# A change to a kernel

A Trainium2 kernel in raw Bass. Each change is traced through the code before it is run; then its result is given, and at the end why.

## The inputs

From the reference program:

~~~python
kernel_name = 'mk_flamingo_gated_d4_seqx_r8_3a62a4'
~~~

The reference program's inputs, by name, type and shape:

~~~text
x: float32 [16, 128, 256]
ctx_2048: float32 [16, 128, 256]
mask_Bx1xSxS_fk0: float32 [16, 1, 128, 128]
mask_BxS2_ik0: int32 [16, 128]
g_xattn: float32 [4]
g_ffn: float32 [4]
L0_xattn_Wq: float32 [128, 128]
L0_xattn_bq: float32 [128]
L0_xattn_Wk: float32 [32, 128]
L0_xattn_bk: float32 [32]
L0_xattn_Wv: float32 [32, 128]
L0_xattn_bv: float32 [32]
L0_xattn_Wo: float32 [128, 128]
L0_xattn_bo: float32 [128]
L0_ffn_gate_w: float32 [8, 256]
L0_ffn_expert_fc1: float32 [8, 176, 256]
L0_ffn_expert_fc2: float32 [8, 176, 256]
L0_ffn_expert_proj: float32 [8, 256, 176]
L0_ffn_shared_fc1: float32 [704, 256]
L0_ffn_shared_fc2: float32 [704, 256]
L0_ffn_shared_proj: float32 [256, 704]
L0_ffn_shared_gate_w: float32 [1, 256]
L1_xattn_Wq: float32 [256, 256]
L1_xattn_Wk: float32 [256, 256]
L1_xattn_Wv: float32 [256, 256]
L1_xattn_Wo: float32 [256, 256]
L1_xattn_gate: float32 [1, 32, 1, 1]
L1_ffn_gate_up_proj: float32 [4, 256, 512]
L1_ffn_down_proj: float32 [4, 256, 256]
L2_xattn_Wq: float32 [256, 256]
L2_xattn_bq: float32 [256]
L2_xattn_Wk: float32 [256, 256]
L2_xattn_bk: float32 [256]
L2_xattn_Wv: float32 [256, 256]
L2_xattn_bv: float32 [256]
L2_xattn_Wo: float32 [256, 256]
L2_xattn_bo: float32 [256]
L2_xattn_ln_gamma: float32 [256]
L2_xattn_ln_beta: float32 [256]
L2_xattn_residual_scale: float32 []
L2_ffn_w_gate: float32 [832, 256]
L2_ffn_w_up: float32 [832, 256]
L2_ffn_w_down: float32 [256, 832]
L3_xattn_Wq: float32 [256, 2048]
L3_xattn_Wk: float32 [256, 512]
L3_xattn_Wv: float32 [256, 512]
L3_xattn_Wo: float32 [2048, 256]
L3_xattn_q_norm_w: float32 [128]
L3_xattn_k_norm_w: float32 [128]
L3_ffn_gate_w: float32 [64, 256]
L3_ffn_gate_up_proj: float32 [64, 256, 192]
L3_ffn_down_proj: float32 [64, 96, 256]
L3_ffn_shared_gate_w: float32 [192, 256]
L3_ffn_shared_up_w: float32 [192, 256]
L3_ffn_shared_down_w: float32 [256, 192]
~~~

## The kernel

This version passes the check below. Parts that the changes do not touch are left out, as marked.

~~~python
from contextlib import ExitStack
import numpy as np
import concourse.bass as bass
from concourse import mybir
F32 = mybir.dt.float32
BF16 = mybir.dt.bfloat16
U32 = mybir.dt.uint32
I32 = mybir.dt.int32
ALU = mybir.AluOpType
ACT = mybir.ActivationFunctionType
AXX = mybir.AxisListType.X
P = 128
NB = 16
S = 128
D = 256
KD = D // P
BANK = 512
BLK = 4
NBLK = NB // BLK
# ... lines 20 to 50 left out
    def up(self, by=1):
        self.total += by
        return self.sem, by
    def now(self):
        return self.sem, self.total
    def at(self, n):
        return self.sem, self.base + n
class Arena:
    def __init__(self, tensor, lo, hi):
        self.tensor, self.at, self.hi = tensor, lo, hi
# ... lines 61 to 72 left out
class Machine:
    def __init__(self, nc, A, out):
# ... lines 75 to 80 left out
        self.X = [self.x_all[:, b * D:(b + 1) * D] for b in range(NB)]
# ... lines 82 to 86 left out
        self.stats = [keep.f32(16) for _ in range(6)]
    def mark(self, name):
        if name not in self.marks:
            self.marks[name] = Mark(self.nc, name)
        mark = self.marks[name]
        mark.base = mark.total
        return mark
# ... lines 94 to 97 left out
def setup(m):
# ... lines 99 to 107 left out
    sp.dma_start(m.X[0], A["x"][0]).then_inc(*m.x_first.up(16))
    sp.dma_start(m.x_all[:, D:BLK * D].rearrange("p (b d) -> p b d", b=BLK - 1), A["x"][1:BLK].rearrange("b s d -> s b d")).then_inc(*m.x_in[0].up(16))
# ... lines 110 to 120 left out
def load_x_block(m, i):
    lo = i * BLK
    m.nc.sync.dma_start(m.x_all[:, lo * D:(lo + BLK) * D].rearrange("p (b d) -> p b d", b=BLK),
                        m.A["x"][lo:lo + BLK].rearrange("b s d -> s b d")).then_inc(*m.x_in[i].up(16))
def ln_stats(m, src, n, var_ready, ring=None):
    ring = ring or m.stats
    dve, chain, s = m.nc.vector, m.chain, ring[n % len(ring)]
    dve.bn_stats(s[:, 0:6], src).then_inc(*chain.up())
    dve.wait_ge(*chain.now())
    dve.bn_aggr(s[:, 6:8], s[:, 0:6]).then_inc(*chain.up())
    dve.wait_ge(*chain.now())
    dve.tensor_scalar(s[:, 8:9], s[:, 7:8], 1.0, EPS_LN, ALU.mult, ALU.add).then_inc(*var_ready.up())
def ln_root(m, n, var_ready, rstd_ready, ring=None):
    ring = ring or m.stats
    pool, s = m.nc.gpsimd, ring[n % len(ring)]
    pool.wait_ge(*var_ready.at(n + 1))
    pool.tensor_tensor(s[:, 8:9], s[:, 8:9], m.half_neg, ALU.pow).then_inc(*rstd_ready.up())
def ln_apply(m, src, dst, n, rstd_ready, ring=None):
    ring = ring or m.stats
    dve, s = m.nc.vector, ring[n % len(ring)]
    dve.wait_ge(*rstd_ready.at(n + 1))
    return dve.tensor_scalar(dst, src, s[:, 6:7], s[:, 8:9], ALU.subtract, ALU.mult)
# ... lines 143 to 170 left out
def l0_attention(m):
# ... lines 172 to 179 left out
    xn_t = [early.f32(T0) for _ in range(3)]
# ... lines 181 to 210 left out
    var_ready, rstd_ready, xn_ready = m.mark("var_ready"), m.mark("rstd_ready"), m.mark("xn_ready")
# ... lines 212 to 218 left out
    top_split, top_turned, top_kept = m.mark("sums_ready"), m.mark("sums_turned"), m.mark("xt_kept")
    valued, av_kept, av_turned, av_read = m.mark("valued"), m.mark("av_scaled"), m.mark("av_summed"), m.mark("av_read")
    out_turned, out_kept, projected, proj_read = m.mark("xn_turned"), m.mark("normed"), m.mark("projected"), m.mark("proj_read")
# ... lines 222 to 244 left out
    def pe_queries(b):
        if b >= 3:
            pe.wait_ge(*ctx_kept.at(b + 1))
        pe.wait_ge(*xn_ready.at(b + 1))
        pe.matmul(q_bank(b)[:, 0:T0], wq, xn_t[b % 3], start=True, stop=True)
        pe.matmul(q_bank(b)[:, T0:2 * T0], wqp, xn_t[b % 3], start=True, stop=True).then_inc(*q_made.up())
# ... lines 251 to 409 left out
    def dve_norm_stats(b):
        dve.wait_ge(*(m.x_in[b // BLK].at(16) if b else m.x_first_in))
        ln_stats(m, m.X[b], b, var_ready)
    def dve_norm(b):
        if b >= 3:
            dve.wait_ge(*q_made.at(b - 2))
        ln_apply(m, m.X[b], xn_t[b % 3], b, rstd_ready).then_inc(*xn_ready.up())
# ... lines 417 to 448 left out
    def dve_split_top(b):
# ... lines 450 to 456 left out
        dve.tensor_tensor(top_rest, top, hi, ALU.subtract).then_inc(*chain.up())
# ... lines 458 to 460 left out
        dve.tensor_tensor(lo, top_rest, mid, ALU.subtract).then_inc(*top_split.up())
# ... lines 462 to 475 left out
    def dve_program():
# ... lines 477 to 480 left out
        for b in range(3):
            dve_norm_stats(b)
        for b in range(3):
            dve_norm(b)
# ... lines 485 to 503 left out
        for u in range(LAST):
# ... lines 505 to 517 left out
            if b + 3 < NB:
                if i == 0:
                    dve_norm_stats(b + 3)
                if i == 2:
                    dve_norm(b + 3)
# ... lines 523 to 533 left out
            if u == LAST - 11:
                ffn.dve_norm_stats(0)
            if u == LAST - 9:
                ffn.dve_norm(0)
# ... lines 538 to 649 left out
    def pool_queries_rest(b):
        q_a, q_b, _, _ = rope_room(b)
        pool.wait_ge(*q_hi.at(b + 1))
        pool.tensor_tensor(q_b, q_a, qpart[b % 2][:, 0], ALU.subtract).then_inc(*q_rest.up())
    def pool_queries_lo(b):
        pool.wait_ge(*q_mid.at(b + 1))
        pool.tensor_tensor(qpart[b % 2][:, 2], rope_room(b)[1], qpart[b % 2][:, 1], ALU.subtract).then_inc(*q_lo.up())
    def pool_keys_rest(b):
        _, _, k_a, k_b = rope_room(b)
        pool.wait_ge(*k_hi.at(b + 1))
        pool.tensor_tensor(k_b[0:32], k_a[0:32], kpart[b % 2][:, 0], ALU.subtract).then_inc(*k_rest.up())
    def pool_keys_lo(b):
        pool.wait_ge(*k_mid.at(b + 1))
        pool.tensor_tensor(kpart[b % 2][:, 2], rope_room(b)[3][0:32], kpart[b % 2][:, 1], ALU.subtract).then_inc(*k_lo.up())
    def pool_add(b):
        pool.wait_ge(*proj_read.at(b + 1))
        pool.tensor_tensor(m.X[b], m.X[b], y_t[b % 2], ALU.add).then_inc(*x_done.up())
    def pool_clear_stack(i):
        pool.memset(q_raw[i], 0.0).then_inc(*stacks_cleared.up())
    def pool_program():
        for i in range(3):
            pool_clear_stack(i)
        for b in range(3):
            ln_root(m, b, var_ready, rstd_ready)
# ... lines 674 to 678 left out
        for u in range(LAST):
# ... lines 680 to 682 left out
            if b + 3 < NB:
                if i == 0:
                    ln_root(m, b + 3, var_ready, rstd_ready)
# ... lines 686 to 770 left out
def l0_ffn(m, ahead, room, wide):
# ... lines 772 to 776 left out
    xn = ahead.f32(BLK * D)
    xt_t = [split_cols(ahead.f32(KD * BANK), KD) for _ in range(2)]
    small = [ahead.f32(400) for _ in range(2)]
    cs_t = [ahead.bf16(BLK * 96) for _ in range(2)]
# ... lines 781 to 785 left out
    var_ready, rstd_ready, xn_ready = m.mark("f_var"), m.mark("f_rstd"), m.mark("xq_ready")
    xn_turned, xt_kept = m.mark("xq_turned"), m.mark("xq_kept")
# ... lines 788 to 798 left out
    def cuts(blk):
        r, at, got = small[blk % 2], 0, {}
        for name, n in (("logit", 9), ("prob", 8), ("top", 8), ("comb", 9), ("eq", 8), ("index", 8), ("mx", 1), ("sum", 1), ("tmp", 9), ("idx", 8)):
            got[name] = r[:, at:at + BLK * n]
            if name == "idx":
                got[name] = got[name].bitcast(U32)
            got[name] = got[name].rearrange("p (b n) -> p b n", b=BLK)
            at += BLK * n
        return got
    def bc8(a):
        return a.broadcast_to([P, BLK, E0])
    def pe_turn_x(blk, k):
        pe.wait_ge(*xn_ready.at(BLK * (blk + 1)))
        if k:
            pe.wait_ge(*xt_kept.at(2 * blk + 1))
        elif blk:
            pe.wait_ge(*ct_ready.at(blk))
        for i in range(BLK):
            last = pe.transpose(pro_bank[:, i * P:(i + 1) * P], xn[:, i * D + k * P:i * D + (k + 1) * P], m.ident)
        last.then_inc(*xn_turned.up())
    def pe_router(blk):
        pe.wait_ge(*xt_kept.at(2 * blk + 2))
        for i in range(BLK):
# ... lines 822 to 824 left out
    def pe_turn_combine(blk):
        pe.wait_ge(*cs_ready.at(blk + 1))
        pb = pro_bank.bitcast(BF16)[0:96, 0:BANK]
        for i in range(BLK):
            last = pe.transpose(pb[:, i * P:(i + 1) * P], cs_t[blk % 2][:, 96 * i:96 * i + 96], m.ident_bf)
        last.then_inc(*cs_turned.up())
    def pe_up(v):
        blk, f = divmod(v, NF0)
        M, fs = rows[f], slice(f * P, f * P + rows[f])
        if f == 0:
            pe.wait_ge(*xt_kept.at(2 * blk + 2))
# ... lines 836 to 842 left out
        blk, f = divmod(v, NF0)
# ... lines 844 to 848 left out
    def pe_down(v):
        blk, f = divmod(v, NF0)
# ... lines 851 to 856 left out
        for i in range(BLK):
# ... lines 858 to 879 left out
    def dve_norm_stats(blk):
        dve.wait_ge(*m.x_l0a.at(BLK * (blk + 1)))
        for i in range(BLK):
            ln_stats(m, m.X[blk * BLK + i], blk * BLK + i, var_ready)
    def dve_norm(blk):
        if blk:
            dve.wait_ge(*xn_turned.at(2 * blk))
        for i in range(BLK):
            n = blk * BLK + i
            ln_apply(m, m.X[n], xn[:, i * D:(i + 1) * D], n, rstd_ready).then_inc(*xn_ready.up())
    def dve_router_logits(blk):
        c, chain = cuts(blk), m.chain
        dve.wait_ge(*gate_made.at(blk + 1))
        dve.tensor_copy(c["logit"], pro_bank[:, 0:16 * BLK].rearrange("p (b n) -> p b n", b=BLK)[:, :, 0:9]).then_inc(*logits_read.up())
# ... lines 894 to 896 left out
        dve.tensor_tensor(c["prob"], c["logit"][:, :, 0:8], bc8(c["mx"]), ALU.subtract).then_inc(*gate_read.up())
    def dve_router_top(blk):
# ... lines 899 to 906 left out
        for i in range(BLK):
            dve.max(c["top"][:, i], c["prob"][:, i]).then_inc(*chain.up())
        dve.wait_ge(*chain.now())
        for i in range(BLK):
# ... lines 911 to 913 left out
    def dve_router_combine(blk):
# ... lines 915 to 917 left out
        iob = iota8.unsqueeze(1).broadcast_to([P, BLK, E0])
# ... lines 919 to 928 left out
    def dve_router_split(blk):
        c, chain = cuts(blk), m.chain
        c4 = cs_t[blk % 2].rearrange("p (b i w) -> p b i w", b=BLK, i=3)
# ... lines 932 to 936 left out
        dve.tensor_tensor(c["tmp"], c["comb"], c4[:, :, 0, 0:9], ALU.subtract).then_inc(*chain.up())
# ... lines 938 to 940 left out
        dve.tensor_tensor(c4[:, :, 2, 0:9], c["tmp"], c4[:, :, 1, 0:9], ALU.subtract).then_inc(*cs_ready.up())
# ... lines 942 to 948 left out
        M, h, th, up = rows[f], h_t[v % 3], th_t[v % 3], up_bank[v % 2]
# ... lines 950 to 958 left out
    def dve_add(blk):
        xs = m.x_all[:, blk * BLK * D:(blk + 1) * BLK * D]
# ... lines 961 to 969 left out
    def dve_program():
        for v in range(2, NV + 1):
# ... lines 972 to 976 left out
            if blk + 1 < NBLK:
                if f == 2:
                    dve_norm_stats(blk + 1)
                if f == 3:
                    dve_norm(blk + 1)
# ... lines 982 to 991 left out
    def act_keep_x(blk, k):
        act.wait_ge(*xn_turned.at(2 * blk + k + 1))
        if blk >= 2:
            act.wait_ge(*upped.at(NF0 * (blk - 1)))
        act.activation(xt_t[blk % 2][:, k], pro_bank, ACT.Copy).then_inc(*xt_kept.up())
# ... lines 997 to 1016 left out
    def pool_roots(blk):
        for n in range(blk * BLK, blk * BLK + BLK):
            ln_root(m, n, var_ready, rstd_ready)
    def pool_program():
        for blk in range(1, NBLK):
# ... lines 1022 to 1038 left out
    stage.dve_clear, stage.dve_norm_stats, stage.dve_norm, stage.dve_select_weights = dve_clear, dve_norm_stats, dve_norm, dve_select_weights
# ... lines 1040 to 1065 left out
def l1_attention(m):
# ... lines 1067 to 1103 left out
    var_ready, rstd_ready, xn_ready = m.mark("var_ready"), m.mark("rstd_ready"), m.mark("xn_ready")
    xn_turned, xt_kept = m.mark("xn_turned"), m.mark("xt_kept")
# ... lines 1106 to 1146 left out
    def pe_turn_x(pair):
        pe_take_pro(xt_kept, pair + 1)
        pe.wait_ge(*xn_ready.at(PAIR * (pair + 1)))
# ... lines 1150 to 1152 left out
        last.then_inc(*xn_turned.up())
    def pe_queries(pair):
        pe_take_pro(q_read, pair + 1)
        pe.wait_ge(*xt_kept.at(pair + 1))
# ... lines 1157 to 1233 left out
        for at, work in ((-26, pe_adapter_keys), (-24, pe_turn_x), (-22, pe_queries), (-16, pe_keys)):
# ... lines 1235 to 1237 left out
        for at, i, work in ((-4, 0, pe_turn_top), (-2, 0, pe_values), (4, 1, pe_turn_top), (7, 1, pe_values), (18, 0, pe_project_out), (29, 1, pe_project_out)):
# ... lines 1239 to 1276 left out
    def dve_norm_stats(pair):
        for i in range(PAIR):
            n = PAIR * pair + i
            ln_stats(m, m.X[n], n, var_ready)
    def dve_norm(pair):
        if pair:
            dve.wait_ge(*xn_turned.at(pair))
        for i in range(PAIR):
            n = PAIR * pair + i
            ln_apply(m, m.X[n], xn[:, i * D:(i + 1) * D], n, rstd_ready).then_inc(*xn_ready.up())
    def dve_rope(pair, made, cos, sin, bank_read, roped, parts_before):
# ... lines 1288 to 1297 left out
        dve.tensor_tensor(v2[0], v2[0], m2[0], ALU.subtract).then_inc(*roped.up())
# ... lines 1299 to 1326 left out
    def dve_split_top(b):
# ... lines 1328 to 1334 left out
        dve.tensor_tensor(top_rest, top, hi, ALU.subtract).then_inc(*chain.up())
# ... lines 1336 to 1338 left out
        dve.tensor_tensor(lo, top_rest, mid, ALU.subtract).then_inc(*top_split.up())
# ... lines 1340 to 1356 left out
    def dve_add(b):
        dve.wait_ge(*projected.at(b + 1))
        dve.scalar_tensor_tensor(m.X[b], pro_bank[:, 0:D], m.gates[:, 1:2], m.X[b], ALU.mult, ALU.add).then_inc(*x_done.up())
    def dve_pro_slot(g):
        for at, work in ((-28, dve_norm_stats), (-26, dve_norm), (-21, dve_rope_queries), (-15, dve_rope_keys)):
            pair = in_pair(g, at)
            if pair and not (pair == 1 and work is dve_norm_stats):
                work(pair)
        for at, i, work in ((-6, 0, dve_mask), (2, 1, dve_mask), (19, 0, dve_add), (30, 1, dve_add)):
# ... lines 1366 to 1368 left out
    def dve_program():
        dve.wait_ge(*m.x_l0f.at(NBLK))
        dve_norm_stats(0)
        dve_norm(0)
        dve_norm_stats(1)
# ... lines 1374 to 1405 left out
    def act_keep_x(pair):
        act.wait_ge(*xn_turned.at(pair + 1))
        if pair >= 2:
            act.wait_ge(*v_made.at(2 * pair - 2))
        act.activation(xt_t[pair % 2], split_cols(pro_bank, KD), ACT.Copy).then_inc(*xt_kept.up())
# ... lines 1411 to 1442 left out
        for at, work in ((-25, act_keep_adapter), (-23, act_keep_x)):
# ... lines 1444 to 1446 left out
        for i, at in enumerate((-24, -20, -14)):
# ... lines 1448 to 1453 left out
        for at, i, work in ((-3, 0, act_keep_top), (-1, 0, act_values), (5, 1, act_keep_top), (8, 1, act_values)):
# ... lines 1455 to 1476 left out
    def pool_rest(n):
        pool.wait_ge(*p_hi.at(n + 1))
        pool.tensor_tensor(tmp, val, split_cols(part_t[n % 2], 3)[:, 0], ALU.subtract).then_inc(*p_rest.up())
    def pool_lo(n):
        pool.wait_ge(*p_mid.at(n + 1))
        pool.tensor_tensor(split_cols(part_t[n % 2], 3)[:, 2], tmp, split_cols(part_t[n % 2], 3)[:, 1], ALU.subtract).then_inc(*p_lo.up())
# ... lines 1483 to 1493 left out
    def pool_roots(pair):
        for i in range(PAIR):
            ln_root(m, PAIR * pair + i, var_ready, rstd_ready)
# ... lines 1497 to 1500 left out
        for i, at in enumerate((-24, -20, -14)):
# ... lines 1502 to 1524 left out
        sp.dma_start(mask_t[b % 2], A["mask1"][b]).then_inc(*mask_in[b % 2].up(16))
    def sp_store_parts(pair, kind):
        n = 3 * pair + KINDS.index(kind)
        p5 = part_t[n % 2].rearrange("p (i c b n) -> p i c b n", i=3, c=KD, b=PAIR)
        sp.wait_ge(*p_lo.at(n + 1))
        for t in range(PAIR):
            for c in range(KD):
                dst = parts_dram[kind][pair * PAIR + t, :, c * P:(c + 1) * P, :].rearrange("i r t -> r i t")
                sp.dma_start(dst, p5[:, :, c, t, :]).then_inc(*parts_out[n % 2].up(16))
    def sp_load_stack(b, kind):
        n = 3 * (b // PAIR) + KINDS.index(kind)
        ring = 2 if kind == "k" else 3
        if b >= ring and kind == "k":
            sp.wait_ge(*scored.at(4 * (b - 2) + 4))
        elif b >= ring:
            sp.wait_ge(*turned.at(16 * (b - 3) + 16))
        else:
            sp.wait_ge(*stack_cleared.at(CLEARED[kind, b]))
        sp.wait_ge(*parts_out[n % 2].at(64 * (n // 2 + 1)))
        for part, cnt, at in TERMS:
            dst = stack_raw[kind][b % ring].bitcast(BF16)[HD1 * at:HD1 * (at + cnt)]
            if kind == "q":
                src = parts_dram[kind][b, part].rearrange("(d h) t -> d (h t)", d=HD1).unsqueeze(0).broadcast_to([cnt, HD1, H1 * S])
            else:
                src = parts_dram[kind][b, 0:cnt].rearrange("i (d h) t -> i d (h t)", d=HD1)
            sp.dma_start(dst, src).then_inc(*stack_in[kind][b % ring].up(16))
    def sp_send_top(b):
        sp.wait_ge(*top_kept.at(b + 1))
        for i in range(3):
            sp.dma_start(stack_raw["q"][b % 3].bitcast(BF16)[ONES_AT + i:ONES_AT + i + 1, :], top_row[b % 2][32 * i:32 * i + 32, :]).then_inc(*top_in[b % 3].up(16))
    def sp_program():
        sp.wait_ge(*m.x_l0f.at(NBLK))
        sp_mask(0)
        sp_mask(1)
        sp_store_parts(0, "a")
        sp_store_parts(0, "q")
        for kind in "aq":
            sp_load_stack(0, kind)
        sp_store_parts(0, "k")
        for p in range(-1, NPAIR):
            if p >= 0 and 2 * p + 2 < NB:
                sp_mask(2 * p + 2)
            if 2 * p + 2 < NB:
                sp_load_stack(2 * p + 2, "k")
            if p >= 0:
                sp_send_top(2 * p + 1)
            if 2 * p + 3 < NB:
                sp_load_stack(2 * p + 3, "a")
                sp_load_stack(2 * p + 3, "q")
            if p + 2 < NPAIR:
                sp_store_parts(p + 2, "a")
            if 2 * p + 3 < NB:
                if p >= 0:
                    sp_mask(2 * p + 3)
                sp_load_stack(2 * p + 3, "k")
            if p + 2 < NPAIR:
                sp_store_parts(p + 2, "q")
            if 2 * p + 2 < NB:
                sp_send_top(2 * p + 2)
            if 2 * p + 4 < NB:
                sp_load_stack(2 * p + 4, "a")
                sp_load_stack(2 * p + 4, "q")
            if p + 2 < NPAIR:
                sp_store_parts(p + 2, "k")
    sp_program()
    dve_program()
    pe_program()
    act_program()
    pool_program()
def l1_ffn(m):
    nc, A = m.nc, m.A
    pe, dve, act, pool, sp = nc.tensor, nc.vector, nc.scalar, nc.gpsimd, nc.sync
    w = m.l1_weights
    HALF = NB * S // E1 // 2
    HB = NB // 2
    NUP = 2 * E1 * KD
    mem = Arena(m.sbuf, WORK_AT, COLS)
    xn_t = [mem.f32(BLK * D) for _ in range(2)]
    xT = mem.f32(KD * NB * S).rearrange("p (k e n) -> p k e n", k=KD, e=E1)
    yT = split_cols(mem.f32(KD * NB * S), KD)
# ... lines 1605 to 1611 stand in the diff
    up_bank = [m.bank(i) for i in range(4)]
    down_bank = [m.bank(4), m.bank(5)]
    turn_bank = m.bank(6, 2)
    y_bank = [turn_bank, turn_bank, m.bank(0, 2), m.bank(2, 2)]
    def job(g):
# ... lines 1617 to 1623 stand in the diff
            for k in range(KD):
                last = pe.transpose(turn_bank[:, (k * BLK + i) * P:(k * BLK + i + 1) * P], xn_t[blk % 2][:, i * D + k * P:i * D + (k + 1) * P], m.ident)
        last.then_inc(*xn_turned.up())
    def pe_up(g):
        half, e, c = job(g)
        if g == 0 or g == NUP // 2:
            pe.wait_ge(*xt_kept.at(2 * half + 2))
        if g >= 4:
            pe.wait_ge(*gated.at(g - 3))
        for n in range(2):
            for k in range(KD):
                last = pe.matmul(up_bank[g % 4][:, n * HALF:(n + 1) * HALF], w.gu[:, e, k, n * D + c * P:n * D + (c + 1) * P], xT[:, k, e, half * HALF:(half + 1) * HALF],
                                 start=(k == 0), stop=(k == KD - 1))
        last.then_inc(*upped.up())
    def pe_down(d):
        e = d % E1
        pe.wait_ge(*gated.at(2 * d + 2))
        if d >= 2:
            pe.wait_ge(*y_kept.at(d - 1))
        for c in range(KD):
            for k in range(KD):
                last = pe.matmul(down_bank[d % 2][:, c * HALF:(c + 1) * HALF], w.down[:, e, k, c * P:(c + 1) * P], h_t[d % 2][:, k], start=(k == 0), stop=(k == KD - 1))
        last.then_inc(*downed.up())
    def pe_turn_y(blk):
        pe.wait_ge(*y_kept.at(E1 * (blk // 2 + 1)))
        if blk == 1:
            pe.wait_ge(*x_done.at(1))
        for i in range(BLK):
            for k in range(KD):
                last = pe.transpose(y_bank[blk][:, (i * KD + k) * P:(i * KD + k + 1) * P], yT[:, k, (blk * BLK + i) * P:(blk * BLK + i + 1) * P], m.ident)
        last.then_inc(*y_turned.up())
    def pe_program():
        pe_turn_x(0)
        pe_turn_x(1)
        for g in range(NUP + 2):
            if g < NUP:
                pe_up(g)
            if g >= 3 and g % 2:
                pe_down((g - 3) // 2)
            if g == 5:
                pe_turn_x(2)
            if g == 7:
                pe_turn_x(3)
            if g == 12:
                pe_turn_y(0)
            if g == 14:
# ... lines 1670 to 1685 stand in the diff
        th, up = th_t[g % 3], up_bank[g % 4]
        dve.wait_ge(*tanhed.at(g + 1))
        dve.scalar_tensor_tensor(th, th, 1.0, up[:, 0:HALF], ALU.add, ALU.mult).then_inc(*silued.up())
        dve.wait_ge(*silued.at(g + 1))
        if d >= 2:
            dve.wait_ge(*downed.at(d - 1))
        dve.scalar_tensor_tensor(h_t[d % 2][:, c], th, 0.5, up[:, HALF:2 * HALF], ALU.mult, ALU.mult).then_inc(*gated.up())
    def dve_add(blk):
        xs = m.x_all[:, blk * BLK * D:(blk + 1) * BLK * D]
        dve.wait_ge(*y_turned.at(blk + 1))
# ... lines 1696 to 1710 stand in the diff
                dve_add(1)
        for blk in range(2, NBLK):
            dve_add(blk)
    def act_keep_x(blk):
        act.wait_ge(*xn_turned.at(blk + 1))
        dst = xT[:, :, :, blk * P:(blk + 1) * P].rearrange("p k e n -> p k n e")
        act.activation(dst, turn_bank.rearrange("p (k n e) -> p k n e", k=KD, e=E1), ACT.Copy).then_inc(*xt_kept.up())
    def act_tanh(g):
        act.wait_ge(*upped.at(g + 1))
        if g >= 3:
            act.wait_ge(*gated.at(g - 2))
        act.activation(th_t[g % 3], up_bank[g % 4][:, 0:HALF], ACT.Tanh, scale=0.5).then_inc(*tanhed.up())
    def act_keep_y(d):
        half, e = divmod(d, E1)
        act.wait_ge(*downed.at(d + 1))
        dst = yT[:, :, half * NB * S // 2:(half + 1) * NB * S // 2].rearrange("p k (n e) -> p k n e", e=E1)[:, :, :, e]
        act.activation(dst, split_cols(down_bank[d % 2], KD), ACT.Copy).then_inc(*y_kept.up())
    def act_program():
        act_keep_x(0)
        act_keep_x(1)
        for g in range(NUP + 2):
            if g < NUP:
                act_tanh(g)
            if g >= 3 and g % 2:
                act_keep_y((g - 3) // 2)
            if g == 5:
# ... lines 1737 to 1746 stand in the diff
    sp_program()
    dve_program()
    pe_program()
    act_program()
    pool_program()
class L2Weights:
    def __init__(self, m):
        self.m, mem = m, Arena(m.sbuf, A_AT, B_AT)
        self.wq, self.wk, self.wv = (split_cols(mem.f32(KD * D), KD) for _ in range(3))
        self.wo = split_cols(mem.f32(KD * D), KD)
        self.bq, self.bk, self.bv = mem.f32(KD), mem.f32(KD), mem.f32(KD)
        self.bo, self.gamma, self.beta = (mem.f32(D) for _ in range(3))
        self.rs = mem.f32(1)
        self.att, self.attb = mem.f32(NB), mem.f32(NB)
        self.mask = mem.f32(NB).bitcast(I32)
        self.raw_at = mem.at
        self.raw = [split_cols(mem.f32(KD * F2), KD) for _ in range(2)] + [split_cols(mem.f32(NF2 * D), NF2)]
        self.raw_end = mem.at
        self.q = [split_cols(mem.bf16(KD * F2), KD) for _ in range(2)] + [split_cols(mem.bf16(NF2 * D), NF2)]
        self.loaded = m.mark("l2_weights_loaded")
    def load(self):
        A, sp, loaded = self.m.A, self.m.nc.sync, self.loaded
        for dst, name in ((self.wq, "l2_wqT"), (self.wk, "l2_wkT"), (self.wv, "l2_wvT"), (self.raw[0], "l2_wgT"), (self.raw[1], "l2_wuT")):
            sp.dma_start(dst, chunks_of(A[name])).then_inc(*loaded.up(16))
        full = F2 // P
        sp.dma_start(self.raw[2][:, 0:full], chunks_of(A["l2_wdT"][0:full * P], full)).then_inc(*loaded.up(16))
        sp.dma_start(self.raw[2][0:F2 - full * P, full], A["l2_wdT"][full * P:]).then_inc(*loaded.up(16))
        sp.dma_start(self.wo, chunks_of(A["l2_wo_rows"])).then_inc(*loaded.up(16))
        for dst, name in ((self.bq, "l2_bq"), (self.bk, "l2_bk"), (self.bv, "l2_bv")):
            sp.dma_start(dst, A[name]).then_inc(*loaded.up(16))
        for n, dst in enumerate((self.bo, self.gamma, self.beta)):
            sp.dma_start(dst, A["l2_rows"][n:n + 1].broadcast_to([P, D])).then_inc(*loaded.up(16))
        sp.dma_start(self.rs, A["l2_rs"].broadcast_to([P, 1])).then_inc(*loaded.up(16))
        sp.dma_start(self.mask, A["mask2T"]).then_inc(*loaded.up(16))
class L3Weights:
    PIECES = 5
    def __init__(self, m):
        self.m, mem = m, Arena(m.sbuf, B_AT, WORK_AT)
        self.wq = split_cols(mem.f32(KD * H3 * HD3), KD)
        self.wk, self.wv = (split_cols(mem.f32(KD * G3 * HD3), KD) for _ in range(2))
        self.wo = split_cols(mem.f32(H3 * D), H3)
        self.w = mem.f32(4)
        self.loaded = m.mark("l3_weights_loaded")
    def load_piece(self, i):
        A, sp, loaded = self.m.A, self.m.nc.sync, self.loaded
        if i < 2:
            sp.dma_start(self.wq[:, i], chunks_of(A["l3_wq"])[:, i]).then_inc(*loaded.up(16))
        elif i == 2:
            sp.dma_start(self.wk, chunks_of(A["l3_wk"])).then_inc(*loaded.up(16))
            sp.dma_start(self.wv, chunks_of(A["l3_wv"])).then_inc(*loaded.up(16))
            sp.dma_start(self.w[:, 0:2], A["l3_qkw"]).then_inc(*loaded.up(16))
        else:
            lo = 8 * (i - 3)
            sp.dma_start(self.wo[:, lo:lo + 8], chunks_of(A["l3_wo"], H3)[:, lo:lo + 8]).then_inc(*loaded.up(16))
def layer_2(m):
    nc, A = m.nc, m.A
    pe, dve, act, pool, sp = nc.tensor, nc.vector, nc.scalar, nc.gpsimd, nc.sync
    w = m.l2_weights
    N = N2
    mem, raw = Arena(m.sbuf, WORK_AT, COLS), Arena(m.sbuf, w.raw_at, w.raw_end)
    xn = mem.f32(PAIR * D)
    xt_t = [split_cols(mem.f32(KD * N), KD) for _ in range(2)]
    val_t = [mem.f32(2 * KD * N) for _ in range(2)]
    part_t = [mem.bf16(3 * KD * N) for _ in range(2)]
    d_t = [mem.f32(8 * P) for _ in range(4)]
    turn_t = [mem.f32(D + P + 8) for _ in range(2)]
    stack = {n: [mem.bf16(H2 * S) for _ in range(2)] for n in "kq"}
    v_t = [mem.f32(H2 * 32) for _ in range(3)]
    attn_t = [mem.f32(2 * P) for _ in range(2)]
    y_t = [mem.f32(D + 16) for _ in range(2)]
    ones, minus_round, row = mem.f32(P), mem.f32(1), mem.f32(D, 1)
    wsum, wscale = mem.f32(16), mem.f32(16)
    n_t = [mem.f32(D) for _ in range(2)]
    xq_t = [split_cols(mem.bf16(D), KD) for _ in range(2)]
    s_t = [mem.f32(16) for _ in range(3)]
    th_t, h_t = ([raw.f32(F2) for _ in range(2)] for _ in range(2))
    ht_t = [raw.bf16(NF2 * P) for _ in range(2)]
    parts_dram = {n: m.dram(f"l2_{n}_parts", [NB, 3, D, S], BF16) for n in "kq"}
    pro_stats, ffn_stats = m.stats[0:4], m.stats[4:6]
    parts_out = [m.mark(f"tile_stored_{i}") for i in range(2)]
    stack_in = {n: [m.mark(f"rows_loaded_{2 * k + i}") for i in range(2)] for k, n in enumerate("kq")}
    cleared, set_ready, scaled, row_made, row_kept = m.mark("cleared_by_dve"), m.mark("l2_set"), m.mark("wo_cleared"), m.mark("k_ready"), m.mark("k_roped")
    var_ready, rstd_ready, xn_ready = m.mark("var_ready"), m.mark("rstd_ready"), m.mark("xn_ready")
    xn_turned, xt_kept, beta_added = m.mark("xn_turned"), m.mark("xt_kept"), m.mark("y_affine")
# ... lines 1831 to 1862 left out
    def pe_turn_x(pair):
        pe.wait_ge(*k_read.at(pair + 1))
        pe.wait_ge(*xn_ready.at(PAIR * (pair + 1)))
# ... lines 1866 to 1868 left out
        last.then_inc(*xn_turned.up())
    def pe_queries(pair):
        pe.wait_ge(*xt_kept.at(pair + 1))
# ... lines 1872 to 1877 left out
    def pe_values(b):
        if b == 0:
            pe.wait_ge(*xt_kept.at(2))
# ... lines 1881 to 1884 left out
        else:
            pe.wait_ge(*xt_kept.at((b + 1) // 2 + 1))
# ... lines 1887 to 2003 left out
    def dve_set():
# ... lines 2005 to 2007 left out
        dve.tensor_scalar(w.attb, w.att, 1.0, 50.0, ALU.subtract, ALU.mult).then_inc(*set_ready.up())
# ... lines 2009 to 2036 left out
    def dve_ternary(n, part, rows):
# ... lines 2038 to 2041 left out
        dve.tensor_scalar(src, src, ROUND, -1.0, ALU.subtract, ALU.max).then_inc(*chain.up())
        dve.wait_ge(*chain.now())
        dve.tensor_scalar(dst, src, 1.0, None, ALU.min).then_inc(*weights_ready.up())
    def dve_norm_stats(pair):
        for i in range(PAIR):
            n = PAIR * pair + i
            ln_stats(m, m.X[n], n, var_ready, pro_stats)
# ... lines 2049 to 2075 left out
    def dve_add_attention(b):
        d, s = y_t[b % 2][:, 0:D], y_t[b % 2][:, D:D + 16]
        dve.scalar_tensor_tensor(d, av_bank[:, 0:D], s[:, 6:7], w.gamma, ALU.subtract, ALU.mult).then_inc(*y_read.up())
# ... lines 2079 to 2081 left out
        dve.scalar_tensor_tensor(m.X[b], d, s[:, 8:9], m.X[b], ALU.mult, ALU.add).then_inc(*x_mid.up())
    def dve_ffn_stats(f):
        dve.wait_ge(*x_mid.at(f + 1))
        ln_stats(m, m.X[f], f, f_var, ffn_stats)
# ... lines 2086 to 2121 left out
    def dve_ffn_add(f):
        dve.wait_ge(*out_scale.at(f + 1))
        dve.wait_ge(*downed.at(f + 1))
        dve.scalar_tensor_tensor(m.X[f], down_bank[:, 0:D], s_t[f % 3][:, 10:11], m.X[f], ALU.mult, ALU.add).then_inc(*x_done.up())
    def dve_program():
        dve.wait_ge(*m.x_l1f.at(NBLK))
        dve_norm_stats(0)
        dve_norm_stats(1)
# ... lines 2130 to 2133 left out
        for i in range(NB + 3):
# ... lines 2135 to 2142 left out
            if i % 2 == 0 and i // 2 + 2 < NPAIR:
                dve_norm_stats(i // 2 + 2)
# ... lines 2145 to 2184 left out
    def act_keep_x(pair):
        act.wait_ge(*xn_turned.at(pair + 1))
        if pair >= 2:
            act.wait_ge(*q_made.at(pair - 1))
        act.activation(xt_t[pair % 2], split_cols(pro_bank, KD), ACT.Copy).then_inc(*xt_kept.up())
# ... lines 2190 to 2208 left out
    def act_less_mean(f):
# ... lines 2210 to 2212 left out
        act.activation(n_t[f % 2], m.X[f], ACT.Identity, bias=ffn_stats[f % 2][:, 6:7], scale=-1.0).then_inc(*f_less.up())
# ... lines 2214 to 2270 left out
    def pool_norm(pair):
        if pair:
            pool.wait_ge(*xn_turned.at(pair))
        for i in range(PAIR):
            n = PAIR * pair + i
            s = pro_stats[n % len(pro_stats)]
            pool.wait_ge(*rstd_ready.at(n + 1))
            pool.tensor_scalar(xn[:, i * D:(i + 1) * D], m.X[n], s[:, 6:7], s[:, 8:9], ALU.subtract, ALU.mult).then_inc(*xn_ready.up())
    def pool_add_beta(b):
        pool.wait_ge(*xn_ready.at(b + 1))
        pool.tensor_tensor(m.X[b], m.X[b], w.beta, ALU.add).then_inc(*beta_added.up())
    def pool_rest(j):
        val, tmp = val_t[j % 2][:, 0:KD * N], val_t[j % 2][:, KD * N:]
        pool.wait_ge(*p_hi.at(j + 1))
        pool.tensor_tensor(tmp, val, split_cols(part_t[j % 2], 3)[:, 0], ALU.subtract).then_inc(*p_rest.up())
    def pool_lo(j):
        pool.wait_ge(*p_mid.at(j + 1))
        pool.tensor_tensor(split_cols(part_t[j % 2], 3)[:, 2], val_t[j % 2][:, KD * N:], split_cols(part_t[j % 2], 3)[:, 1], ALU.subtract).then_inc(*p_lo.up())
# ... lines 2289 to 2303 left out
    def pool_program():
        pool.wait_ge(*m.x_l1f.at(NBLK))
        for n in range(4):
            ln_root(m, n, var_ready, rstd_ready, pro_stats)
        pool_norm(0)
        pool_rest(0)
        pool_norm(1)
# ... lines 2311 to 2318 left out
        for i in range(NB + 3):
# ... lines 2320 to 2331 left out
            if i % 2 == 0 and pair < NPAIR:
                for n in range(PAIR * pair, PAIR * pair + PAIR):
                    ln_root(m, n, var_ready, rstd_ready, pro_stats)
                pool_norm(pair)
# ... lines 2336 to 2388 left out
def l3_attention(m):
# ... lines 2390 to 2410 left out
    before_f, before, ones, zeros = mem.f32(P), mem.bf16(P), mem.bf16(P), mem.f32(DX)
# ... lines 2412 to 2418 left out
    pro_stats, route_stats = m.stats[0:4], m.stats[4:6]
    router_in, set_ready = m.mark("l3_router_loaded"), m.mark("l2_set")
    var_ready, rstd_ready, xn_ready = m.mark("var_ready"), m.mark("rstd_ready"), m.mark("xn_ready")
    xn_turned, xt_kept = m.mark("xn_turned"), m.mark("xt_kept")
# ... lines 2423 to 2437 left out
        r, at, got = small[b % 2], 0, {}
# ... lines 2439 to 2449 left out
    def pe_turn_x(pair):
        pe.wait_ge(*xn_ready.at(PAIR * (pair + 1)))
        pe_take_misc(xt_kept, pair + 1)
# ... lines 2453 to 2455 left out
        last.then_inc(*xn_turned.up())
    def pe_queries(pair, g):
        n = G3 * pair + g
        if g == 0:
            pe.wait_ge(*xt_kept.at(pair + 1))
# ... lines 2461 to 2610 left out
    def dve_norm_stats(pair):
        for i in range(PAIR):
            n = PAIR * pair + i
            ln_stats(m, m.X[n], n, var_ready, pro_stats)
    def dve_norm(pair):
        if pair:
            dve.wait_ge(*xn_turned.at(pair))
        for i in range(PAIR):
            n = PAIR * pair + i
            ln_apply(m, m.X[n], xn[:, i * D:(i + 1) * D], n, rstd_ready, pro_stats).then_inc(*xn_ready.up())
# ... lines 2621 to 2675 left out
    def dve_add(b):
        dve.wait_ge(*projected.at(b + 1))
        dve.scalar_tensor_tensor(m.X[b], out_bank[:, 0:D], m.gates[:, 3:4], m.X[b], ALU.mult, ALU.add).then_inc(*x_done.up())
    def dve_route_stats(b):
        dve.wait_ge(*x_done.at(b + 1))
        ln_stats(m, m.X[b], b, r_var, route_stats)
    def dve_route_norm(b):
        if b >= 2:
            dve.wait_ge(*route.scattered[b % 2].at(96 * (b // 2)))
        ln_apply(m, m.X[b], xr_t[b % 2][:, 0:D], b, r_rstd, route_stats).then_inc(*xr_ready.up())
# ... lines 2686 to 2726 left out
    def dve_program():
        dve.wait_ge(*m.x_l2.at(NB))
        dve_norm_stats(0)
        dve_norm_stats(1)
        dve_norm(0)
# ... lines 2732 to 2735 left out
        dve_norm(1)
# ... lines 2737 to 2741 left out
        for u in range(NU + 13):
# ... lines 2743 to 2759 left out
            if r == 1 and b % 2 == 0 and b // 2 + 2 < NPAIR:
                dve_norm_stats(b // 2 + 2)
            if u < NU:
                dve_normalise(u)
            if r == 2 and b % 2 == 0 and b // 2 + 2 < NPAIR:
                dve_norm(b // 2 + 2)
# ... lines 2766 to 2775 left out
    def act_keep_x(pair):
        act.wait_ge(*xn_turned.at(pair + 1))
        if pair >= 2:
            act.wait_ge(*q_made.at(G3 * (pair - 1)))
        act.activation(xt_t[pair % 2], split_cols(misc, KD), ACT.Copy).then_inc(*xt_kept.up())
# ... lines 2781 to 2875 left out
    def pool_program():
        pool.wait_ge(*m.x_l2.at(NB))
        for n in range(4):
            ln_root(m, n, var_ready, rstd_ready, pro_stats)
# ... lines 2880 to 2882 left out
        for u in range(NU + 13):
# ... lines 2884 to 2888 left out
            if r == 1 and b % 2 == 0 and b // 2 + 2 < NPAIR:
                for i in range(PAIR):
                    ln_root(m, PAIR * (b // 2 + 2) + i, var_ready, rstd_ready, pro_stats)
# ... lines 2892 to 2915 left out
def l3_experts(m):
# ... lines 2917 to 2945 left out
    turned, x_kept, upped, tanhed, silued, gated = (m.mark(n) for n in ("diff_turned", "xt_kept", "scored", "exped", "maxed", "normed"))
    h_turned, h_kept, downed, y_kept = (m.mark(n) for n in ("xn_turned", "e_kept", "valued", "av_read"))
    s_norm, s_turned, s_kept, s_upped, s_tanhed, s_silued = (m.mark(n) for n in ("xn_ready", "k_roped", "k_bank_read", "k_projected", "k_squared", "k_var"))
# ... lines 2949 to 3040 left out
        th, h, up = he_t[n % 2][:, 0:I3], he_t[n % 2][:, I3:2 * I3], up_bank[n % 2]
# ... lines 3042 to 3050 left out
    def dve_shared_norm(b):
# ... lines 3052 to 3054 left out
        dve.tensor_scalar(sx_t[b % 2], m.X[b], s[:, 0:1], s[:, 1:2], ALU.subtract, ALU.mult).then_inc(*s_norm.up())
    def dve_shared_gate(b):
        h, up = sh_t[b % 2], up_bank[b % 2]
# ... lines 3058 to 3061 left out
    def dve_shared_add(b):
        dve.wait_ge(*s_downed.at(b + 1))
        dve.scalar_tensor_tensor(m.X[b], down_bank[b % 2][:, 0:D], m.gates[:, 7:8], m.X[b], ALU.mult, ALU.add).then_inc(*x_shared.up())
# ... lines 3065 to 3076 left out
    def dve_combine(b):
# ... lines 3078 to 3085 left out
        dve.scalar_tensor_tensor(m.X[b], g3[:, 0], m.gates[:, 7:8], m.X[b], ALU.mult, ALU.add).then_inc(*x_done.up())
    def dve_combine_rest(b):
# ... lines 3088 to 3092 left out
        dve.scalar_tensor_tensor(m.X[b], g3[:, 3], m.gates[:, 7:8], m.X[b], ALU.mult, ALU.add).then_inc(*chain.up())
# ... lines 3094 to 3187 left out
    def sp_program():
# ... lines 3189 to 3212 left out
        for b in range(FIRST + 2):
            if b < FIRST:
                sp.wait_ge(*x_done.at(b + 1))
                sp.dma_start(m.out[b], m.X[b]).then_inc(*stored.up(16))
            if b >= 2:
                sp.wait_ge(*x_shared.at(FIRST + b - 1))
                sp.dma_start(m.out[FIRST + b - 2], m.X[FIRST + b - 2]).then_inc(*stored.up(16))
# ... lines 3220 to 3332 left out
~~~

## The check

Each version is built for the chip and then run in the instruction-level simulator with its race detector on. The run must end, and the outputs must be finite and agree with the reference within bounds. A version can fail by a data race, a semaphore race, a deadlock, NaN or inf, wrong values, a read of memory that it has not written, or a refusal by the build. The simulator fills memory that was never written with NaN and refuses most reads of bytes that still belong to an earlier tile.

## Change 1, to the kernel above

~~~diff
--- before.py
+++ after.py
@@ -1605,7 +1605,7 @@
     th_t = [mem.f32(HALF) for _ in range(3)]
     h_t = [split_cols(mem.f32(KD * HALF), KD) for _ in range(2)]
     var_ready, rstd_ready, xn_ready = m.mark("var_ready"), m.mark("rstd_ready"), m.mark("xn_ready")
-    xn_turned, xt_kept = m.mark("xn_turned"), m.mark("xt_kept")
+    late_ready, xn_turned, xt_kept = m.mark("y_affine"), m.mark("xn_turned"), m.mark("xt_kept")
     upped, tanhed, silued, gated = m.mark("scored"), m.mark("exped"), m.mark("maxed"), m.mark("normed")
     downed, y_kept, y_turned = m.mark("projected"), m.mark("ctx_kept"), m.mark("ctx_turned")
     x_done = m.x_l1f = m.mark("x_after_l1_ffn")
@@ -1617,7 +1617,10 @@
         half, h = divmod(g, E1 * KD)
         return (half, *divmod(h, KD))
     def pe_turn_x(blk):
-        pe.wait_ge(*xn_ready.at(BLK * (blk + 1)))
+        if blk < 2:
+            pe.wait_ge(*xn_ready.at(BLK * (blk + 1)))
+        else:
+            pe.wait_ge(*late_ready.at(BLK * (blk - 1)))
         if blk:
             pe.wait_ge(*xt_kept.at(blk))
         for i in range(BLK):
@@ -1670,16 +1673,13 @@
                 pe_turn_y(1)
         pe_turn_y(2)
         pe_turn_y(3)
-    def dve_norm(n):
-        blk, i = divmod(n, BLK)
+    def dve_norm_stats(n):
+        if n >= HB + len(m.stats):
+            dve.wait_ge(*late_ready.at(n - len(m.stats) - HB + 1))
         ln_stats(m, m.X[n], n, var_ready)
-        if n >= 1:
-            dve_norm_apply(n - 1)
     def dve_norm_apply(n):
         blk, i = divmod(n, BLK)
-        if blk >= 2 and i == 0:
-            dve.wait_ge(*xn_turned.at(blk - 1))
-        ln_apply(m, m.X[n], xn_t[blk % 2][:, i * D:(i + 1) * D], n, rstd_ready).then_inc(*xn_ready.up())
+        ln_apply(m, m.X[n], xn_t[blk][:, i * D:(i + 1) * D], n, rstd_ready).then_inc(*xn_ready.up())
     def dve_gate(g):
         half, e, c = job(g)
         d = g // 2
@@ -1696,15 +1696,18 @@
         dve.scalar_tensor_tensor(xs, y_bank[blk], m.gates[:, 5:6], xs, ALU.mult, ALU.add).then_inc(*x_done.up())
     def dve_program():
         dve.wait_ge(*m.x_l1a.at(NB))
-        for n in range(HB):
-            dve_norm(n)
+        dve_norm_stats(0)
+        for n in range(1, HB):
+            dve_norm_stats(n)
+            dve_norm_apply(n - 1)
+        dve_norm_stats(HB)
         dve_norm_apply(HB - 1)
+        for n in range(HB + 1, HB + BLK):
+            dve_norm_stats(n)
         for g in range(NUP):
-            if g < HB:
-                ln_stats(m, m.X[HB + g], HB + g, var_ready)
+            if g < BLK:
+                dve_norm_stats(HB + BLK + g)
             dve_gate(g)
-            if g < HB:
-                dve_norm_apply(HB + g)
             if g == 13:
                 dve_add(0)
             if g == 15:
@@ -1737,10 +1740,19 @@
                 act_keep_x(2)
             if g == 7:
                 act_keep_x(3)
+    def pool_norm(n):
+        blk, i = divmod(n, BLK)
+        st = m.stats[n % len(m.stats)]
+        if i == 0:
+            pool.wait_ge(*xn_turned.at(blk - 1))
+        pool.wait_ge(*rstd_ready.at(n + 1))
+        pool.tensor_scalar(xn_t[blk % 2][:, i * D:(i + 1) * D], m.X[n], st[:, 6:7], st[:, 8:9], ALU.subtract, ALU.mult).then_inc(*late_ready.up())
     def pool_program():
         pool.wait_ge(*m.x_l1a.at(NB))
         for n in range(NB):
             ln_root(m, n, var_ready, rstd_ready)
+            if n >= HB:
+                pool_norm(n)
     def sp_program():
         sp.wait_ge(*m.x_l1a.at(NB))
         m.l2_weights.load()
~~~

### Trace

1. The hunks in order.
- Marks: `late_ready` is added on the semaphore named "y_affine"; `xn_turned` and `xt_kept` are unchanged.
- `pe_turn_x`: blocks 0 and 1 wait on `xn_ready` at 4 and 8; blocks 2 and 3 wait on `late_ready` at 4 and 8.
- `dve_norm` becomes `dve_norm_stats`, with a `late_ready` wait from n = 14 on. `dve_norm_apply` loses its `xn_turned` wait and indexes `xn_t[blk]`.
- `dve_program`: statistics 0..11 come before the gate loop and 12..15 inside trips g = 0..3; applies cover only 0..7.
- `pool_norm` is new: GpSimd writes `xn_t` for n = 8..15 and increments `late_ready`. `pool_program` calls it after each root from n = 8.

2. Constants. NB = 16, so HB = 8; BLK = 4. `m.stats` has 6 tiles. `up_bank` holds two HALF pieces in one 512-column bank. HALF = 256 would fit with E1 = 4 and NUP = 16, which agrees with the calls at g == 13 and g == 15. The trips g < 4 exist in any such case.

3. Does the statistics ring overwrite a live slot on the DVE side? The DVE order is stats 0, then (stats 1, apply 0) up to (stats 7, apply 6), then stats 8, apply 7, and stats 9, 10, 11. Stats 6 takes slot 0 after apply 0. Stats 8 takes slot 2 (previous user 2), stats 9 slot 3 (3), stats 10 slot 4 (4) and stats 11 slot 5 (5); all those applies are issued earlier on DVE. In the loop, g = 0 does stats 12 in slot 0 (previous user 6) and g = 1 does stats 13 in slot 1 (previous user 7). Both were applied by DVE behind `dve.wait_ge(*rstd_ready.at(n + 1))`, so GpSimd's root write to column 8 is also behind them. These are reads followed by later writes, each `ln_stats` between them holding waits on `chain.now()`.

4. What of slots whose last reader is GpSimd? Stats 14 takes slot 2, last read by `pool_norm(8)`. The guard is `n >= HB + len(m.stats)`, 14 >= 14, and it waits for `late_ready.at(14 - 6 - 8 + 1)` = 1, the increment on `pool_norm(8)` itself. Stats 15 takes slot 3 and waits for 2, that of `pool_norm(9)`. No later statistic exists in this stage, so the threshold is exact.

5. Does `pool_norm(n)` read finished statistics? Column 6 comes from `bn_aggr`, which DVE waits for through `chain` before the variance `tensor_scalar` that raises `var_ready`. `ln_root(n)` on GpSimd waits for `var_ready.at(n + 1)` just before. Column 8 is written by GpSimd's own pow; `pool.wait_ge(*rstd_ready.at(n + 1))` stands between that and the read. A wait or an explicit drain is needed there. The wait is present.

6. The `xn_t` buffers. Block 2 goes to `xn_t[0]`, which PE reads in `pe_turn_x(0)`; at n = 8, `blk - 1` = 1, so the wait is `xn_turned.at(1)`. Block 3 goes to `xn_t[1]`; at n = 12 the wait is `xn_turned.at(2)`. Trips i = 1..3 stand behind that wait in the same queue. DVE's older writes to the same bytes reach GpSimd through `xn_ready`, then PE, then `xn_turned`. DVE's `xn_t[blk]` sees only blk 0 and 1, since n stops at 7, so its removed `xn_turned` wait had only served blocks 2 and 3.

7. Does PE see whole blocks? `pe_turn_x(2)` waits for 4, the increments of n = 8..11. `pe_turn_x(3)` waits for 8, through n = 15. All come from one engine in one order. `xn_ready` now counts 8 in this stage; the waits at 4 and 8 match. The next stage calls `m.mark("xn_ready")`, whose `mark.base = mark.total` follows the smaller total.

8. Can "y_affine" collide? `layer_2` takes it as `beta_added`; its base becomes the total after these 8 increments. Its incrementer `pool_add_beta` sits behind `pool.wait_ge(*m.x_l1f.at(NBLK))`. That count needs `dve_add(3)`, which follows PE's `y_turned`, issued after `pe_turn_x(3)` waited for `late_ready` 8. DVE's waits at 1 and 2 are also before its adds. Earlier users of the name, if any, are in left-out lines; no collision can be read from the printed ones.

9. `m.X[n]` for n = 8..15 is now read by GpSimd. Its writers before are behind `pool.wait_ge(*m.x_l1a.at(NB))`. The next writers are `dve_add(2)` and `dve_add(3)`, behind `y_turned` 3 and 4. PE raises those after its wait for `late_ready` 8, and matmuls complete in program order. `dve_add(0)` and `dve_add(1)` touch X[0..7] only. The concurrent DVE `bn_stats` only reads X.

10. Is there a cycle? DVE at g = 2 needs `pool_norm(8)`, which needs `var_ready` 9 (stats 8, issued before the loop) and `xn_turned` 1. That needs `xn_ready` 4, hence roots 0..3, which GpSimd issues before any blocking norm. `xn_turned` 2 needs `xn_ready` 8 and `xt_kept` 1; apply 7 needs root 7, also before `pool_norm(8)`. At g = 3 DVE needs `pool_norm(9)`, whose statistics precede the loop. `pool_norm(12)` needs stats 12 at g = 0, which waits for nothing from GpSimd beyond what is done; gate 0 waits on ACT and PE, which need only `xt_kept` 2. PE at g = 5 needs late norms 8..11, and later, at g = 7, norms 12..15; stats 15 precedes gate 3. `pe_up(5)` needs gate counts only up to 2. The chain is acyclic.

11. Removed DVE waits on `rstd_ready` 9..16: do later slot writes still have an order? `layer_2` begins its DVE statistics after `x_l1f` NBLK, and DVE's adds carry `y_turned` behind `late_ready` 8, thus after every root and norm here. Slots 0..5 are free by then.

12. Legality: `pool.tensor_scalar` takes SBUF fp32 operands and two [P, 1] fp32 scalars, the same form as `layer_2`'s `pool_norm`. No PSUM operand is involved. The arithmetic is the same subtract and multiply, so values stay within bounds. The name `dve_norm` has no printed caller left in `l1_ffn`.

13. Weighing: no fault was found. The riskiest access is DVE's rewrite of ring slots 2 and 3 at stats 14 and 15 while GpSimd still may read them; `dve.wait_ge(*late_ready.at(n - len(m.stats) - HB + 1))` closes it with counts 1 and 2. The remaining doubt is any hidden earlier use of "y_affine". The forecast is a pass.

Verdict before the run: it passes the check (chance of passing: 93 in 100).

### Result

The version passed the check. It also gave the right result on a Trainium2 chip.

## Why change 1 passed

A near version failed with a semaphore race:

~~~text
SemaphoreRace: Pool (I-15028) increments semaphore 159:xn_ready from 40 to 41 and is not ordered after PE (I-14748)'s wait for it >= 40, which can be met by DVE (I-14616) (incremented it to 40) and also by this update: on hardware the wait may pass after either.
~~~

From that version to this one:

~~~diff
--- before.py
+++ after.py
@@ -1606,5 +1606,5 @@
     h_t = [split_cols(mem.f32(KD * HALF), KD) for _ in range(2)]
     var_ready, rstd_ready, xn_ready = m.mark("var_ready"), m.mark("rstd_ready"), m.mark("xn_ready")
-    xn_turned, xt_kept = m.mark("xn_turned"), m.mark("xt_kept")
+    late_ready, xn_turned, xt_kept = m.mark("y_affine"), m.mark("xn_turned"), m.mark("xt_kept")
     upped, tanhed, silued, gated = m.mark("scored"), m.mark("exped"), m.mark("maxed"), m.mark("normed")
     downed, y_kept, y_turned = m.mark("projected"), m.mark("ctx_kept"), m.mark("ctx_turned")
@@ -1618,5 +1618,8 @@
         return (half, *divmod(h, KD))
     def pe_turn_x(blk):
-        pe.wait_ge(*xn_ready.at(BLK * (blk + 1)))
+        if blk < 2:
+            pe.wait_ge(*xn_ready.at(BLK * (blk + 1)))
+        else:
+            pe.wait_ge(*late_ready.at(BLK * (blk - 1)))
         if blk:
             pe.wait_ge(*xt_kept.at(blk))
@@ -1673,5 +1676,5 @@
     def dve_norm_stats(n):
         if n >= HB + len(m.stats):
-            dve.wait_ge(*xn_ready.at(n - len(m.stats) + 1))
+            dve.wait_ge(*late_ready.at(n - len(m.stats) - HB + 1))
         ln_stats(m, m.X[n], n, var_ready)
     def dve_norm_apply(n):
@@ -1744,5 +1747,5 @@
             pool.wait_ge(*xn_turned.at(blk - 1))
         pool.wait_ge(*rstd_ready.at(n + 1))
-        pool.tensor_scalar(xn_t[blk % 2][:, i * D:(i + 1) * D], m.X[n], st[:, 6:7], st[:, 8:9], ALU.subtract, ALU.mult).then_inc(*xn_ready.up())
+        pool.tensor_scalar(xn_t[blk % 2][:, i * D:(i + 1) * D], m.X[n], st[:, 6:7], st[:, 8:9], ALU.subtract, ALU.mult).then_inc(*late_ready.up())
     def pool_program():
         pool.wait_ge(*m.x_l1a.at(NB))
~~~

The place most easily broken is PE's wait in `pe_turn_x(1)`, `pe.wait_ge(*xn_ready.at(BLK * (blk + 1)))`, base plus 8. In the near version `pool_norm` ended in `.then_inc(*xn_ready.up())`, so DVE and Pool both raised that semaphore. The message's 40 fits a base of 32 from the two attention stages, and its Pool update from 40 to 41 is likely `pool_norm(8)`.

`pool_norm(8)` waits only for `xn_turned.at(1)`, raised by `pe_turn_x(0)`, and for root 8. `dve_norm_stats(HB)` is issued before `dve_norm_apply(HB - 1)`, so by the code Pool's update can land before apply 7. PE could then see 40 while the last tile of `xn_t[1]` is unwritten (not run on a chip).

Here Pool raises `late_ready`, so inside this stage only DVE raises `xn_ready`. `pe_turn_x(2)` and `pe_turn_x(3)` wait for `late_ready` 4 and 8, and stats 14 and 15 for 1 and 2, all Pool's. `layer_2` has Pool raise `xn_ready` again, but behind `pool.wait_ge(*m.x_l1f.at(NBLK))`. The deciding rule is the one behind the message: an increment that could also meet a wait must be ordered after that wait or after the increments that the wait counted.

The trace in hindsight. The forecast was right. Step 7 comes nearest: it notes that the late increments "all come from one engine in one order" and that `xn_ready` counts 8. It never says that Pool raising `xn_ready` could meet PE's wait for 8 before apply 7. Step 13 instead names the rewrite of ring slots 2 and 3 as riskiest; that risk is real and is closed by waits 1 and 2.

Step 10 omits `pe_down(1)`, which at g = 5 waits for `gated` 4 before `pe_turn_x(2)`; gate 3 needs only late norm 9, so no cycle forms. Steps 8 and 13 left earlier uses of "y_affine" to unseen lines; the pass settles that for the checker.

To carry over. When part of a loop's work moves to another engine, check whether the new engine's increments can meet a wait meant for the old engine's, especially where its first increment does not wait for the old engine's last. A separate semaphore per incrementing engine removes that ambiguity.
